# Graph neural network forward pass with edge gathers and layer normalization

A Trainium2 kernel in raw Bass, and a series of changes to it. Each change is traced through the code, then its result is given.

The kernel keeps node features `xs` and accumulators `acc` in SBUF as windows of 128 nodes, and works through them in chunks of `CW` = 7 windows. Edge passes run in rounds of 32 items: the Pool engine gathers rows from DRAM tables by indirect DMA, the tensor engine multiplies them by one-hot matrices into PSUM banks, and the vector engine consumes the products. Between passes, chunk loops apply layer norm and linear layers on the vector, scalar and tensor engines, while the sync engine stores each finished chunk to a table for the next gather. Each engine has its own program, and order between engines inside a block is given by explicit semaphore counts; `Steps` raises a semaphore for each vector step and then waits for that count.

## The inputs

The reference program's inputs, by name, type and shape:

~~~text
x: float32 [12500, 128]
src: int32 [200000]
dst: int32 [200000]
edge_weight: float32 [200000]
node_vec1: float32 [12500, 1]
L0_gnn_W1: float32 [128, 256]
L0_gnn_b1: float32 [256]
L0_gnn_W2: float32 [256, 128]
L0_gnn_b2: float32 [128]
L1_gnn_W: float32 [128, 128]
L1_gnn_b: float32 [128]
L2_gnn_W: float32 [128, 128]
L2_gnn_b: float32 [128]
L3_gnn_Wf: float32 [256, 1]
L3_gnn_bf: float32 [1]
L3_gnn_f_gamma: float32 [1]
L3_gnn_f_beta: float32 [1]
L3_gnn_Wg: float32 [4, 256, 32]
L3_gnn_bg: float32 [4, 32]
L3_gnn_g_gamma: float32 [4, 32]
L3_gnn_g_beta: float32 [4, 32]
L3_gnn_n_gamma: float32 [128]
L3_gnn_n_beta: float32 [128]
~~~

## The kernel

This version passes the check below. Parts that the changes do not touch are left out, as marked.

~~~python
from contextlib import ExitStack
import concourse.bass as bass
import concourse.mybir as mybir
P = 128
F = 128
HALF = 16
BODY = 2 * HALF
CW = 7
ACW = F + 2
PSLOTS = 4
LN_EPS = 1e-5
NORM_EPS = 1e-12
BN_EPS = 1e-5
TINY = 1e-30
class Steps:
    def __init__(self, eng, sem, start, per_round):
        self.eng, self.sem, self.start, self.n, self.per_round = eng, sem, start, 0, per_round
    def __call__(self, ins):
        self.n += 1
        ins.then_inc(self.sem, 1)
        self.eng.wait_ge(self.sem, self.start + self.n)
    def end(self):
        assert self.n == self.per_round, self.n
def gnn_kernel(nc, x, src, dst, edge_weight, node_vec1, L0_W1, L0_b1, L0_W2, L0_b2, L1_W, L1_b, L2_W, L2_b,
               Wf, bf, f_gamma, f_beta, Wg, bg, g_gamma, g_beta, n_gamma, n_beta, out):
    f32, i32, i16 = mybir.dt.float32, mybir.dt.int32, mybir.dt.int16
    ALU, ACT, AX = mybir.AluOpType, mybir.ActivationFunctionType, mybir.AxisListType
    DVE, PE = mybir.EngineType.DVE, mybir.EngineType.PE
    N, E = x.shape[0], src.shape[0]
    HID = L0_W1.shape[1]
    HM = HID // P
    NH, HD = bg.shape
    NW = -(-N // P)
    NT = -(-E // P)
    ROUNDS = -(-(NT + NW) // BODY)
    NI = ROUNDS * BODY
    HALVES = 2 * ROUNDS
    TROWS = NI - NW
    NTAB = NI + BODY
    CHUNKS = NW // CW
    assert CHUNKS * CW == NW and NI % P == 0 and TROWS >= NT
    IG = NI // P
    NPAD = NW * P
    TAIL = N - (NW - 1) * P
    ETAIL = E - (NT - 1) * P
    FAR = 1 << 20
    CC = CW * F
    SCW = F + 1
    ctx = ExitStack()
    with ctx:
        def sb(name, shape, dt=f32):
            return ctx.enter_context(nc.sbuf_tensor(name, shape, dt))
        def sem(name):
            return ctx.enter_context(nc.semaphore(name))
        def dram(name, shape, dt=f32):
            return nc.dram_tensor(name, shape, dt, kind="Internal").ap()
# ... lines 57 to 102 left out
        bank = [ctx.enter_context(nc.psum_tensor(f"bank{b}", [P, 512], f32)) for b in range(8)]
# ... lines 104 to 110 left out
        def dyn(ap, start, n):
            return ap[:, bass.ds(start, n)]
        def windows(ap, w, n=1):
            return ap[:, bass.ds(w, n), 0:F]
        def node_rows(tab, c):
            return tab[bass.ds(c * CW * P, CW * P), :].rearrange("(w p) f -> p w f", p=P)
# ... lines 117 to 120 left out
        def chunk(ap):
            return ap.rearrange("p (w f) -> p w f", f=F)
# ... lines 123 to 153 left out
        SEARCH = 2 * (CW + 1) + 2 * 4
        SEARCHED = 1 + SEARCH * (CHUNKS // 2)
        MERGED = SEARCHED + 7
        with nc.Block() as block:
            @block.gpsimd
            def _(pool):
# ... lines 160 to 177 left out
                with pool.Fori(0, CHUNKS // 2) as i:
                    for b in range(2):
                        pool.wait_ge(s_dve, 1 + SEARCH * i + (b + 1) * (CW + 1))
                        pool.sem_inc(s_act, 1)
                        for k in range(CW):
                            pool.indirect_dma_start(
                                out=found_i[:, b, k, :], out_offset=None, in_=dst_rows,
                                in_offset=bass.IndirectOffsetOnAxis(ap=tile_idx[:, b * CW + k:b * CW + k + 1], axis=0),
                            ).then_inc(gathered[b * CW + k], 16)
                with pool.Fori(0, IG) as g:
                    pool.wait_ge(s_dve, MERGED + 2 * g + 1)
                    pool.sem_inc(s_act, 1)
                    for k, rows_of in enumerate((src_rows, dst_rows, ew_rows)):
                        o = got[:, k, :]
                        pool.indirect_dma_start(
                            out=o if k == 2 else o.bitcast(i32), out_offset=None, in_=rows_of,
                            in_offset=bass.IndirectOffsetOnAxis(ap=tcol, axis=0)).then_inc(gathered[2 * CW + k], 16)
            @block.sync
            def _(sp):
                sp.wait_ge(s_pad, 3)
                full = (NT - 1) * P
                for rows_of, a, pad in ((dst_rows, dst, pads.bitcast(i32)[:, P:2 * P]), (src_rows, src, pads.bitcast(i32)[:, 0:P]),
                                        (ew_rows, edge_weight, pads[:, 0:P])):
                    sp.dma_start(rows_of[0:NT - 1, :], a[0:full].rearrange("(t e) -> t e", e=P)).then_inc(s_rows, 16)
                    sp.dma_start(rows_of[NT - 1:NT, 0:ETAIL], a[full:E].rearrange("(t e) -> t e", t=1)).then_inc(s_rows, 16)
                    if ETAIL < P:
# ... lines 204 to 211 left out
                sp.wait_ge(s_win, 16)
                sp.dma_start(win_tab[:], item_win.rearrange("(o i) -> o i", o=1)).then_inc(s_win, 16)
                sp.wait_ge(s_added, PSLOTS)
                sp.dma_start(dl_rows[NI:NTAB, :], no_dst).then_inc(s_win, 16)
                with sp.Fori(0, IG) as g:
                    sp.wait_ge(s_dlrow, g + 1)
                    sp.sem_inc(s_tick, 1)
                    sp.dma_start(dl_rows[bass.ds(g * P, P), :], got_f[:, 1, :]).then_inc(s_dlout, 16)
                sp.wait_ge(s_win, 48)
                sp.wait_ge(s_dlout, 16 * IG)
            @block.scalar
            def _(act):
                act.wait_ge(s_pad, 3)
                act.dma_start(xs[:, 0:NW - 1, :], x[0:(NW - 1) * P, :].rearrange("(w p) f -> p w f", p=P)).then_inc(s_x, 16)
                act.dma_start(xs[0:TAIL, NW - 1, :], x[(NW - 1) * P:N, :]).then_inc(s_x, 16)
                loads = [
                    (w1[:], L0_W1), (w2[:], L0_W2.rearrange("(m p) f -> p m f", p=P)),
                    (wload[:, 0, :], L1_W), (wload[:, 1, :], L2_W), (b1c[:], L0_b1.rearrange("(m p) -> p m", p=P)),
                    (rows[:, B2, 0:F], L0_b2.rearrange("(o f) -> o f", o=1)),
                    (rows[:, BL1, 0:F], L1_b.rearrange("(o f) -> o f", o=1)),
                    (rows[:, BL2, 0:F], L2_b.rearrange("(o f) -> o f", o=1)),
                    (rows[:, BGF, 0:F], bg.rearrange("(o h) k -> o (h k)", o=1)),
                    (rows[:, BGF, F:SCW], bf.rearrange("(o f) -> o f", o=1)),
                    (rows[:, GAMMA, 0:F], g_gamma.rearrange("(o h) k -> o (h k)", o=1)),
                    (rows[:, GAMMA, F:SCW], f_gamma.rearrange("(o f) -> o f", o=1)),
                    (rows[:, BETA, 0:F], g_beta.rearrange("(o h) k -> o (h k)", o=1)),
                    (rows[:, BETA, F:SCW], f_beta.rearrange("(o f) -> o f", o=1)),
                    (rows[:, NGAMMA, 0:F], n_gamma.rearrange("(o f) -> o f", o=1)),
# ... lines 240 to 255 left out
                nc.scalar.activation(deg_r, deg, ACT.Sqrt).then_inc(s_cnt, 1)
                with act.Fori(0, IG) as g:
                    act.wait_ge(gathered[2 * CW], 16 * g + 16)
                    nc.scalar.copy(got_f[:, 0, :], got[:, 0, :].bitcast(i32)).then_inc(s_kept, 1)
                    act.wait_ge(s_tr, g + 1)
                    nc.scalar.copy(dyn(src_tab, g * P, P), bank[0][:, 0:P])
                    nc.scalar.copy(dyn(ew_tab, g * P, P), bank[0][:, 2 * P:3 * P]).then_inc(s_kept, 1)
            @block.vector
            def _(dve):
                nc.vector.memset(src_tab[:, NI:NTAB], 0)
                nc.vector.memset(dl_tab[:, NI:NTAB], -1.0)
                nc.vector.memset(ew_tab[:, NI:NTAB], 0.0)
                nc.vector.memset(acc[:, :, 0:F], 0.0)
                nc.vector.memset(acc[:, :, F:F + 1], 1.0)
                nc.vector.memset(acc[:, :, F + 1:ACW], 0.0)
                nc.vector.memset(no_dst, -1.0).then_inc(s_added, PSLOTS)
                dve.wait_ge(s_last, 16)
                nc.vector.tensor_copy(last_f, last_i).then_inc(s_lastc, 1)
                for c in range(0, TROWS, 512):
                    n = min(512, TROWS - c)
                    dve.wait_ge(s_lastb, c // 512 + 1)
# ... lines 277 to 307 left out
                step(nc.vector.tensor_tensor(bound[:, 0:NW], bank[5][:, 0:NW], wplus1[:, 0:NW], ALU.add))
                step(nc.vector.tensor_tensor(le, bound[:, 0:NW].unsqueeze(1).to_broadcast([P, IG, NW]),
                                             item_id[:, 0:IG].unsqueeze(2).to_broadcast([P, IG, NW]), ALU.is_le))
                step(nc.vector.tensor_reduce(item_w[:, 0:IG], le, AX.X, ALU.add))
                nc.vector.tensor_scalar(item_w128[:, 0:IG], item_w[:, 0:IG], float(P), None, ALU.mult)
                nc.vector.tensor_scalar(item_off, item_w[:, 0:IG], float(ACW), None, ALU.mult).then_inc(s_wout, 1)
                step(nc.vector.tensor_tensor(item_t, item_id[:, 0:IG], item_w[:, 0:IG], ALU.subtract))
                step.end()
                with dve.Fori(0, IG) as g:
                    step = Steps(dve, s_dve, MERGED + 2 * g, 2)
                    step(nc.vector.tensor_scalar(tcol, dyn(item_t, g, 1), 0, None, ALU.add))
                    dve.wait_ge(gathered[2 * CW + 1], 16 * g + 16)
                    dve.wait_ge(s_dlout, 16 * g)
                    nc.vector.tensor_scalar(got_f[:, 1, :], got[:, 1, :].bitcast(i32), dyn(item_w128, g, 1), None,
                                            ALU.subtract).then_inc(s_dlrow, 1)
                    dve.wait_ge(s_tr, g + 1)
                    dve.wait_ge(gathered[2 * CW + 2], 16 * g + 16)
                    step(nc.vector.tensor_scalar(dyn(dl_tab, g * P, P), bank[1][:, 0:P], 0.0, None, ALU.add))
                    step.end()
                step = Steps(dve, s_dve, MERGED + 2 * IG, 1)
                dve.wait_ge(s_cnt, 1)
                step(nc.vector.reciprocal(dinv[:], deg_r))
            @block.tensor
            def _(pe):
# ... lines 332 to 336 left out
                for c in range(0, TROWS, 512):
                    n = min(512, TROWS - c)
                    nc.tensor.matmul(bank[c // 512][:, 0:n], ones[0:1, :], last_f[:, c:c + n], start=True, stop=True).then_inc(s_lastb, 1)
                pe.wait_ge(s_dve, SEARCHED + 1)
                nc.tensor.matmul(bank[4][:, 0:NW], shift, row_ptr[:, 0:NW], start=True, stop=False)
                nc.tensor.matmul(bank[4][:, 0:NW], wrap, row_ptr[:, 1:NW + 1], start=False, stop=True)
                nc.tensor.matmul(bank[5][:, 0:NW], first, tile_cnt[:, 1:NW + 1], start=True, stop=True).then_inc(s_pe, 1)
                with pe.Fori(0, IG) as g:
                    pe.wait_ge(s_kept, 2 * g + 1)
                    pe.wait_ge(s_dlrow, g + 1)
                    pe.wait_ge(s_dve, MERGED + 2 * g + 1)
                    pe.wait_ge(gathered[2 * CW + 2], 16 * g + 16)
                    nc.tensor.transpose(bank[0][:, 0:P], got_f[:, 0, :], ident[:])
                    nc.tensor.transpose(bank[1][:, 0:P], got_f[:, 1, :], ident[:])
                    nc.tensor.transpose(bank[0][:, 2 * P:3 * P], got[:, 2, :], ident[:]).then_inc(s_tr, 1)
        PSPLIT = [(0, 4), (4, CW)]
        std, rstd = small[:, 0, 0:CW], small[:, 1, 0:CW]
        def layernorm_steps(dve, step, w0, s_root, roots, scale, to, tmp):
            dve.sem_inc(s_tick, 1)
            for k in range(CW):
                last = nc.vector.bn_stats(stats[:, k, :], windows(xs, w0 + k).rearrange("p w f -> p (w f)"))
            step(last)
            dve.sem_inc(s_tick, 1)
            for k in range(CW):
                last = nc.vector.bn_aggr(mv[:, k, :], stats[:, k, :])
            step(last)
            dve.wait_ge(s_root, roots)
            step(nc.vector.reciprocal(rstd, std))
            step(nc.vector.tensor_tensor(rstd, rstd, dyn(scale, w0, CW), ALU.mult))
# ... lines 366 to 370 left out
        LN_STEPS = 6
        def layernorm_root(s_root):
            nc.scalar.activation(std, mv[:, :, 1], ACT.Sqrt, bias=eps_ln[:]).then_inc(s_root, 1)
        def transpose_chunk(of, s_tr):
            for b, (k0, k1) in enumerate(PSPLIT):
                for k in range(k0, k1):
                    last = nc.tensor.transpose(bank[b][:, (k - k0) * F:(k - k0 + 1) * F], of[:, k, :], ident[:])
            last.then_inc(s_tr, 1)
# ... lines 379 to 382 left out
        def linear_chunk(of_t, w, brow, s_lin):
            for b, (k0, k1) in enumerate(PSPLIT):
                for k in range(k0, k1):
                    o = bank[2 + b][:, (k - k0) * F:(k - k0 + 1) * F]
                    nc.tensor.matmul(o, of_t[:, k * F:(k + 1) * F], w, start=True, stop=False)
                    last = nc.tensor.matmul(o, ones[0:1, :], rows[:, brow, 0:F], start=False, stop=True)
            last.then_inc(s_lin, 1)
        def add_linear(step, w0):
            for b, (k0, k1) in enumerate(PSPLIT):
                v = windows(xs, w0 + k0, k1 - k0)
                last = nc.vector.tensor_tensor(v, v, chunk(bank[2 + b][:, 0:(k1 - k0) * F]), ALU.add)
            step(last)
        def store_table(sp, c, s_table):
            sp.sem_inc(s_tick, 1)
            sp.dma_start(node_rows(table, c), windows(acc, c * CW, CW)).then_inc(s_table, 16)
        def stage_indices(h, q):
            nc.scalar.copy(idx_stage[:, h, :], dyn(src_tab, q * HALF, HALF)).then_inc(s_staged, 1)
        def gather_rounds(pool, no, tab, slots):
            with pool.Fori(0, ROUNDS) as i:
                for h in range(2):
                    pool.wait_ge(s_staged, no * (HALVES + 2) + 2 * i + h + 1)
                    pool.sem_inc(s_tick, 1)
                    for u in range(h * HALF, (h + 1) * HALF):
                        pool.indirect_dma_start(
# ... lines 407 to 409 left out
        def item_windows(q, engine):
            _, vals = nc.values_load_multi_w_load_instructions(
                win_tab[0:1, bass.ds(q * HALF, HALF)], engines=[engine], min_val=0, max_val=NW * ACW,
                skip_runtime_bounds_check_because="an item's window is one of the windows")
            return vals
# ... lines 415 to 419 left out
                def _(pool):
                    gather_rounds(pool, no, table, ring_n)
                @block.scalar
                def _(act):
                    stage_indices(0, 0)
                    stage_indices(1, 1)
                    with act.Fori(0, ROUNDS) as i:
                        for h in range(2):
                            act.wait_ge(s_added, PSLOTS + items0 + BODY * i + (h + 1) * HALF)
                            act.sem_inc(s_tick, 1)
                            stage_indices(h, 2 * i + h + 2)
# ... lines 431 to 452 left out
                def _(pe):
                    with pe.Fori(0, ROUNDS) as i:
                        for h in range(2):
                            pe.wait_ge(s_onehot, no * (HALVES + 1) + 2 * i + h + 1)
                            for u in range(h * HALF, (h + 1) * HALF):
                                pe.wait_ge(s_added, items0 + BODY * i + u + 1)
                                pe.wait_ge(gathered[u], 16 * gathers[u] + 16 * i + 16)
                                o = bank[u % PSLOTS]
                                last = nc.tensor.matmul(o[:, 0:F], onehot[:, u, :], ring_n[:, u, :], start=True, stop=True)
                                if count_weights:
                                    last = nc.tensor.matmul(o[:, F:F + 1], onehot[:, u, :], dyn(ew_tab, BODY * i + u, 1),
                                                            start=True, stop=True)
                                last.then_inc(s_prod, 1)
# ... lines 466 to 470 left out
            def _(dve):
                nc.vector.tensor_tensor(deg_r, dinv[:], is_node[:], ALU.mult).then_inc(s_mask, 1)
                dve.wait_ge(s_mask, 1)
                with dve.Fori(0, CHUNKS) as c:
                    step = Steps(dve, s_v, LN_STEPS * c, LN_STEPS)
                    layernorm_steps(dve, step, c * CW, s_root, c + 1, deg_r, windows(acc, c * CW, CW), chunk(work[:, 0, :]))
                    step.end()
            @block.scalar
            def _(act):
                with act.Fori(0, CHUNKS) as c:
                    act.wait_ge(s_v, LN_STEPS * c + 2)
                    layernorm_root(s_root)
            @block.sync
            def _(sp):
                with sp.Fori(0, CHUNKS) as c:
                    sp.wait_ge(s_v, LN_STEPS * (c + 1))
                    store_table(sp, c, s_table)
                sp.wait_ge(s_table, 16 * CHUNKS)
# ... lines 489 to 491 left out
        HC = CC // 2
        with nc.Block() as block:
            @block.vector
            def _(dve):
# ... lines 496 to 502 left out
                with dve.Fori(0, CHUNKS) as c:
                    step = Steps(dve, s_v, 4 + 2 * c, 2)
                    y = chunk(work[:, 0, :])
                    step(nc.vector.tensor_tensor(y, windows(acc, c * CW, CW), over_f(dyn(dinv, c * CW, CW)), ALU.mult))
                    dve.wait_ge(s_lin, c + 1)
                    for b, (k0, k1) in enumerate(PSPLIT):
                        last = nc.vector.tensor_tensor(windows(acc, c * CW + k0, k1 - k0), chunk(bank[6 + b][:, 0:(k1 - k0) * F]),
                                                       over_f(dyn(dinv, c * CW + k0, k1 - k0), k1 - k0), ALU.mult)
                    step(last)
                    step.end()
            @block.tensor
            def _(pe):
                with pe.Fori(0, CHUNKS) as c:
                    pe.wait_ge(s_v, 4 + 2 * c + 1)
                    pe.wait_ge(s_h1, c)
                    transpose_chunk(chunk(work[:, 0, :]), s_tr)
                    pe.wait_ge(s_kept, c + 1)
                    for m in range(HM):
                        for j in range(2):
                            last = nc.tensor.matmul(bank[2 + 2 * m + j][:, 0:HC], w1[:, m * P:(m + 1) * P],
                                                    work[:, 1, j * HC:(j + 1) * HC], start=True, stop=True)
                    last.then_inc(s_hid, 1)
                    pe.wait_ge(s_h1, c + 1)
                    for b, (k0, k1) in enumerate(PSPLIT):
                        for k in range(k0, k1):
                            for m in range(HM):
                                last = nc.tensor.matmul(bank[6 + b][:, (k - k0) * F:(k - k0 + 1) * F],
                                                        work[:, 2 + m, k * F:(k + 1) * F], w2[:, m, :],
                                                        start=(m == 0), stop=(m == HM - 1))
                    last.then_inc(s_lin, 1)
            @block.scalar
            def _(act):
                act.wait_ge(s_v, 1)
                nc.scalar.activation(deg_r, deg, ACT.Sqrt).then_inc(s_root, 1)
                with act.Fori(0, CHUNKS) as c:
                    act.wait_ge(s_tr, c + 1)
                    keep_transposed(work[:, 1, :], s_kept)
                    act.wait_ge(s_hid, c + 1)
                    for m in range(HM):
                        for j in range(2):
                            last = nc.scalar.activation(work[:, 2 + m, j * HC:(j + 1) * HC], bank[2 + 2 * m + j][:, 0:HC],
                                                        ACT.Relu, bias=b1c[:, m:m + 1])
                    last.then_inc(s_h1, 1)
            @block.sync
            def _(sp):
                with sp.Fori(0, CHUNKS) as c:
                    sp.wait_ge(s_v, 4 + 2 * c + 2)
                    store_table(sp, c, s_table)
                sp.wait_ge(s_table, 16 * CHUNKS)
# ... lines 552 to 556 left out
        with nc.Block() as block:
            @block.vector
            def _(dve):
                dve.wait_ge(s_wide, 1)
                step = Steps(dve, s_v, 0, 1)
                step(nc.vector.tensor_copy(wide[:, 0, 0:F], bank[1][:, 0:F]))
                with dve.Fori(0, CHUNKS) as c:
                    step = Steps(dve, s_v, 1 + L1_STEPS * c, L1_STEPS)
                    y, xc = chunk(work[:, 0, :]), windows(xs, c * CW, CW)
                    step(nc.vector.tensor_tensor(y, windows(acc, c * CW, CW), over_f(dyn(dinv, c * CW, CW)), ALU.mult))
                    step(nc.vector.tensor_tensor(y, y, over_w(wide[:, 0, 0:F]), ALU.add))
                    step(nc.vector.tensor_tensor(xc, xc, y, ALU.add))
                    layernorm_steps(dve, step, c * CW, s_root, c + 1, is_node, windows(acc, c * CW, CW), y)
                    step.end()
                dve.wait_ge(s_tot, CHUNKS + 1)
                dve.wait_ge(s_table, 16 * CHUNKS)
                nc.vector.tensor_copy(wide[:, 0, 0:F], bank[0][:, 0:F])
                nc.vector.memset(acc[:, 0:NW // 2, 0:F], 0.0)
            @block.gpsimd
            def _(pool):
                nc.gpsimd.memset(zero_row, 0.0).then_inc(s_zero, 1)
                pool.wait_ge(s_tot, CHUNKS + 1)
                pool.wait_ge(s_table, 16 * CHUNKS)
                nc.gpsimd.memset(acc[:, NW // 2:NW, 0:F], 0.0)
            @block.tensor
            def _(pe):
                nc.tensor.matmul(bank[1][:, 0:F], ones[0:1, :], rows[:, B2, 0:F], start=True, stop=True).then_inc(s_wide, 1)
                pe.wait_ge(s_zero, 1)
                nc.tensor.matmul(bank[0][:, 0:F], ones[:], zero_row, start=True, stop=False, skip_group_check=True)
                with pe.Fori(0, CHUNKS) as c:
                    pe.wait_ge(s_v, 1 + L1_STEPS * (c + 1))
                    for k in range(CW):
                        last = nc.tensor.matmul(bank[0][:, 0:F], ones[:], windows(acc, c * CW + k).rearrange("p w f -> p (w f)"),
                                                start=False, stop=False, skip_group_check=True)
                    last.then_inc(s_tot, 1)
                nc.tensor.matmul(bank[0][:, 0:F], ones[:], zero_row, start=False, stop=True, skip_group_check=True).then_inc(s_tot, 1)
            @block.scalar
            def _(act):
                with act.Fori(0, CHUNKS) as c:
                    act.wait_ge(s_v, 1 + L1_STEPS * c + 3 + 2)
                    layernorm_root(s_root)
            @block.sync
            def _(sp):
                with sp.Fori(0, CHUNKS) as c:
                    sp.wait_ge(s_v, 1 + L1_STEPS * (c + 1))
                    store_table(sp, c, s_table)
                sp.wait_ge(s_table, 16 * CHUNKS)
# ... lines 604 to 628 left out
            def _(pe):
                with pe.Fori(0, CHUNKS) as c:
                    pe.wait_ge(s_v, L2_STEPS * c + 5)
                    transpose_chunk(chunk(work[:, 0, :]), s_tr)
                    pe.wait_ge(s_kept, c + 1)
                    linear_chunk(work[:, 2, :], w_l1[:], BL1, s_lin)
            @block.scalar
            def _(act):
                with act.Fori(0, CHUNKS) as c:
                    act.wait_ge(s_v, L2_STEPS * c + 1)
                    nc.scalar.activation(work[:, 1, :], work[:, 0, :], ACT.Square).then_inc(s_sq, 1)
                    act.wait_ge(s_v, L2_STEPS * c + 2)
                    nc.scalar.activation(norm, sumsq, ACT.Sqrt).then_inc(s_norm, 1)
                    act.wait_ge(s_tr, c + 1)
                    keep_transposed(work[:, 2, :], s_kept)
                    act.wait_ge(s_v, L2_STEPS * c + 6 + 2)
                    layernorm_root(s_root)
            @block.sync
            def _(sp):
                with sp.Fori(0, CHUNKS) as c:
                    sp.wait_ge(s_v, L2_STEPS * (c + 1))
                    store_table(sp, c, s_table)
                sp.wait_ge(s_table, 16 * CHUNKS)
# ... lines 652 to 655 left out
        ZSPLIT = [(k, min(k + 3, CW)) for k in range(0, CW, 3)]
        pstage = ring[:, 0:CW, :]
        with nc.Block() as block:
            @block.vector
            def _(dve):
                with dve.Fori(0, CHUNKS) as c:
                    step = Steps(dve, s_v, L3_STEPS * c, L3_STEPS)
                    y, h, xc = chunk(work[:, 0, :]), chunk(work[:, 2, :]), windows(xs, c * CW, CW)
                    step(nc.vector.tensor_tensor(y, windows(acc, c * CW, CW), over_f(dyn(dinv2, c * CW, CW)), ALU.mult))
                    dve.wait_ge(s_lin, c + 1)
                    add_linear(step, c * CW)
                    layernorm_steps(dve, step, c * CW, s_root, c + 1, is_node, h, y)
                    step(nc.vector.tensor_tensor(xc, xc, h, ALU.add))
                    dve.wait_ge(s_proj, c + 1)
                    for b, (k0, k1) in enumerate(ZSPLIT):
                        last = nc.vector.tensor_scalar(acc[:, bass.ds(c * CW + k0, k1 - k0), 0:SCW],
                                                       bank[5 + b][:, 0:(k1 - k0) * SCW].rearrange("p (w f) -> p w f", f=SCW),
                                                       0.0, None, ALU.add)
                    step(last)
                    step.end()
            @block.tensor
            def _(pe):
                with pe.Fori(0, CHUNKS) as c:
                    pe.wait_ge(s_v, L3_STEPS * c + 1)
                    transpose_chunk(chunk(work[:, 0, :]), s_tr)
                    pe.wait_ge(s_kept, 2 * c + 1)
                    pe.wait_ge(s_pkept, c)
                    linear_chunk(work[:, 1, :], w_l2[:], BL2, s_lin)
                    pe.wait_ge(s_v, L3_STEPS * c + 2 + LN_STEPS)
                    transpose_chunk(chunk(work[:, 2, :]), s_tr)
                    pe.wait_ge(s_kept, 2 * c + 2)
                    for part in range(2):
                        for b, (k0, k1) in enumerate(ZSPLIT):
                            for k in range(k0, k1):
                                last = nc.tensor.matmul(bank[2 + 3 * part + b][:, (k - k0) * SCW:(k - k0 + 1) * SCW],
                                                        work[:, 1, k * F:(k + 1) * F], w_z[:, part, :], start=True, stop=True)
                    last.then_inc(s_proj, 1)
            @block.scalar
            def _(act):
                with act.Fori(0, CHUNKS) as c:
                    act.wait_ge(s_tr, 2 * c + 1)
                    keep_transposed(work[:, 1, :], s_kept)
                    act.wait_ge(s_v, L3_STEPS * c + 2 + 2)
                    layernorm_root(s_root)
                    act.wait_ge(s_tr, 2 * c + 2)
                    keep_transposed(work[:, 1, :], s_kept)
                    act.wait_ge(s_proj, c + 1)
                    act.wait_ge(s_table, 16 * c)
                    for b, (k0, k1) in enumerate(ZSPLIT):
                        nc.scalar.copy(pstage[:, k0:k1, 0:SCW], bank[2 + b][:, 0:(k1 - k0) * SCW].rearrange("p (w f) -> p w f", f=SCW))
                    nc.scalar.copy(pstage[:, :, SCW], dyn(node_w, c * CW, CW)).then_inc(s_pkept, 1)
            @block.sync
            def _(sp):
                with sp.Fori(0, CHUNKS) as c:
                    sp.wait_ge(s_pkept, c + 1)
                    sp.sem_inc(s_tick, 1)
                    sp.dma_start(node_rows(ptable, c), pstage).then_inc(s_table, 16)
                sp.wait_ge(s_table, 16 * CHUNKS)
        s_dl, s_in, s_sq, s_stat, s_zout, s_zero = (sem(n) for n in (
            "z_dst", "z_in_window", "z_square", "z_stat", "z_out", "z_zero"))
        no = 4
        items0 = no * NI
        dl_wide = work[:].rearrange("p a c -> p (a c)")[:, 0:HALF * P]
        onehot_t = onehot[:].rearrange("p (h u) f -> p h (u f)", h=2)
        z_stats = bank[7]
        zero_stats = work[:].rearrange("p a c -> p (a c)")[:, HALF * P:HALF * P + ACW + SCW]
        in_win = sc16[:, 0:2, :]
        low = sc16[:, 2, :]
        with nc.Block() as block:
            @block.gpsimd
            def _(pool):
                nc.gpsimd.memset(zero_stats, 0.0).then_inc(s_zero, 1)
                gather_rounds(pool, no, ptable, ring)
            @block.sync
            def _(sp):
                def load_dst(q):
                    sp.sem_inc(s_tick, 1)
                    sp.dma_start(dl_wide, dl_rows[bass.ds(q * HALF, HALF), :].rearrange("i e -> (i e)").partition_broadcast(P)).then_inc(s_dl, 16)
                load_dst(0)
                with sp.Fori(0, ROUNDS) as i:
                    for h in range(2):
                        q = 2 * i + h
                        sp.wait_ge(s_onehot, no * (HALVES + 1) + q + 1)
                        load_dst(q + 1)
                        sp.wait_ge(s_added, PSLOTS + items0 + (q + 1) * HALF)
                        sp.sem_inc(s_tick, 1)
                        sp.dma_start(zrows[bass.ds(q, 1), :, :].rearrange("o p (u f) -> p (o u) f", f=ACW), zbuf[:, :, 0:ACW]).then_inc(s_zout, 16)
                sp.wait_ge(s_zout, 16 * HALVES)
                sp.wait_ge(s_dl, 16 * (HALVES + 1))
            @block.vector
            def _(dve):
                def build(h, q):
# ... lines 748 to 754 left out
                with dve.Fori(0, ROUNDS) as i:
                    for h in range(2):
# ... lines 757 to 760 left out
                        for u in range(HALF):
# ... lines 762 to 764 left out
                            dve.wait_ge(gathered[s], 16 * gathers[s] + 16 * i + 16)
                            nc.vector.tensor_tensor(zbuf[:, u, 0:ACW], bank[u % PSLOTS][:, 0:ACW], ring[:, s, :], ALU.add).then_inc(s_added, 1)
            @block.tensor
            def _(pe):
                pe.wait_ge(s_zero, 1)
                nc.tensor.matmul(z_stats[0:1, 0:ACW + SCW], ones[:, 0:1], zero_stats, start=True, stop=False, skip_group_check=True)
                def summed(i, h, u):
                    pe.wait_ge(s_sq, BODY * i + h * HALF + u + 1)
                    nc.tensor.matmul(z_stats[0:1, 0:ACW + SCW], in_win[:, h, u:u + 1], zbuf[:, u, :],
                                     start=False, stop=False, skip_group_check=True).then_inc(s_stat, 1)
                with pe.Fori(0, ROUNDS) as i:
                    for h in range(2):
                        pe.wait_ge(s_onehot, no * (HALVES + 1) + 2 * i + h + 1)
                        at = item_windows(2 * i + h, PE)
                        for u in range(HALF):
                            pe.wait_ge(s_added, items0 + BODY * i + h * HALF + u + 1)
                            nc.tensor.matmul(bank[u % PSLOTS][:, 0:ACW], onehot_t[:, h, u * P:(u + 1) * P],
                                             acc_flat[:, bass.ds(at[u], ACW)], start=True, stop=True).then_inc(s_prod, 1)
                            if u >= 2:
                                summed(i, h, u - 2)
# ... lines 785 to 788 left out
            def _(act):
                stage_indices(0, 0)
                stage_indices(1, 1)
                with act.Fori(0, ROUNDS) as i:
                    for h in range(2):
                        for u in range(HALF):
                            act.wait_ge(s_added, PSLOTS + items0 + BODY * i + h * HALF + u + 1)
                            nc.scalar.activation(zbuf[:, u, ACW:ACW + SCW], zbuf[:, u, 0:SCW], ACT.Square).then_inc(s_sq, 1)
                        stage_indices(h, 2 * i + h + 2)
        for u in range(BODY):
# ... lines 799 to 801 left out
        with nc.Block() as block:
            @block.vector
            def _(dve):
# ... lines 805 to 816 left out
                step(nc.vector.tensor_tensor(shift_r, shift_r, rows[:, BETA, :], ALU.add))
                dve.wait_ge(s_wide, 1)
                step(nc.vector.tensor_copy(wide[:, 0:2, :], bank[6][:, 0:2 * SCW].rearrange("p (a f) -> p a f", a=2)))
                step.end()
# ... lines 821 to 823 left out
            def _(pool):
                nc.gpsimd.memset(acc[:, NW // 2:NW + 1, 0:SCW], 0.0)
            @block.scalar
            def _(act):
                act.wait_ge(s_v, 5)
                nc.scalar.activation(var, var, ACT.Sqrt, bias=eps_ln[0:1, :]).then_inc(s_root, 1)
            @block.tensor
            def _(pe):
                pe.wait_ge(s_v, 11)
                nc.tensor.matmul(bank[6][:, 0:2 * SCW], ones[0:1, :], rows[:, RT2:RT3 + 1, :].rearrange("p a f -> p (a f)"),
                                 start=True, stop=True).then_inc(s_wide, 1)
        s_z = [sem(f"msg_z{h}") for h in range(2)]
        s_v, s_scaled, s_th, s_ex, s_t = (sem(n) for n in (
# ... lines 837 to 840 left out
        zn = work[:].rearrange("p a c -> p (a c)")[:, 0:HALF * F].rearrange("p (u f) -> p u f", f=F)
        t = zbuf[:, :, ACW:ACW + F]
        M_STEPS = 5
        oh0 = no * (HALVES + 1)
        with nc.Block() as block:
            @block.sync
            def _(sp):
                def load_z(h, q):
                    sp.sem_inc(s_tick, 1)
                    sp.dma_start(z_in[:, h], zrows[bass.ds(q, 1), :, :].rearrange("o p (u f) -> p (o u) f", f=ACW)).then_inc(s_z[h], 16)
                load_z(0, 0)
                load_z(1, 1)
                with sp.Fori(0, ROUNDS - 1) as i:
                    for h in range(2):
                        sp.wait_ge(s_v, M_STEPS * (2 * i + h) + M_STEPS)
                        sp.wait_ge(s_scaled, 2 * i + h + 1)
                        load_z(h, 2 * i + h + 2)
            @block.gpsimd
            def _(pool):
                with pool.Fori(0, ROUNDS) as i:
                    for h in range(2):
                        pool.wait_ge(s_v, M_STEPS * (2 * i + h))
                        pool.sem_inc(s_tick, 1)
                        pool.wait_ge(s_z[h], 16 * i + 16)
                        nc.gpsimd.tensor_tensor(zn, z_in[:, h, :, 0:F], over_w(wide[:, 0, 0:F], HALF), ALU.mult).then_inc(s_scaled, 1)
            @block.scalar
            def _(act):
                with act.Fori(0, ROUNDS) as i:
                    for h in range(2):
                        q = 2 * i + h
                        act.wait_ge(s_v, M_STEPS * q + 1)
                        nc.scalar.activation(sc16[:, 1, :], sc16[:, 0, :], ACT.Tanh, scale=0.5).then_inc(s_th, 1)
                        act.wait_ge(s_v, M_STEPS * q + 2)
                        nc.scalar.activation(sc16[:, 3, :], sc16[:, 2, :], ACT.Exp, scale=0.5).then_inc(s_ex, 1)
                        act.wait_ge(s_v, M_STEPS * q + 4)
                        nc.scalar.activation(t, zn, ACT.Tanh, scale=0.5).then_inc(s_t, 1)
# ... lines 877 to 905 left out
            def _(pe):
                with pe.Fori(0, ROUNDS) as i:
                    for h in range(2):
                        q = 2 * i + h
                        pe.wait_ge(s_onehot, oh0 + q + 1)
                        pe.wait_ge(s_v, M_STEPS * q + 5)
                        for u in range(HALF):
                            pe.wait_ge(s_added, items0 + BODY * i + h * HALF + u + 1)
                            nc.tensor.matmul(bank[u % PSLOTS][:, 0:SCW], onehot[:, h * HALF + u, :], zbuf[:, u, 0:SCW],
                                             start=True, stop=True).then_inc(s_prod, 1)
        s_v, s_tot, s_sq, s_root, s_wide, s_zero, s_out = (sem(n) for n in (
            "end_steps", "end_total", "end_square", "end_root", "end_wide", "end_zero", "end_out"))
        TOP = CHUNKS * 4
        MID = TOP + 1
        LOW = MID + CHUNKS * 2
        with nc.Block() as block:
            @block.vector
            def _(dve):
# ... lines 924 to 933 left out
                dve.wait_ge(s_tot, CHUNKS + 1)
                step(nc.vector.tensor_scalar(wide[:, 0, 0:F], bank[0][:, 0:F], 1.0 / N, None, ALU.mult))
                with dve.Fori(0, CHUNKS) as c:
                    step = Steps(dve, s_v, MID + 2 * c, 2)
                    hc = windows(acc, c * CW, CW)
                    step(nc.vector.tensor_tensor(hc, hc, over_w(wide[:, 0, 0:F]), ALU.subtract))
                    step(nc.vector.tensor_tensor(hc, hc, over_f(dyn(is_node, c * CW, CW)), ALU.mult))
                    step.end()
                step = Steps(dve, s_v, LOW, 4)
                dve.wait_ge(s_tot, 2 * CHUNKS + 2)
                step(nc.vector.tensor_scalar(wide[:, 1, 0:F], bank[1][:, 0:F], 1.0 / N, None, ALU.mult))
                dve.wait_ge(s_root, 1)
                step(nc.vector.reciprocal(wide[:, 1, 0:F], wide[:, 1, 0:F]))
                dve.wait_ge(s_wide, 1)
                step(nc.vector.tensor_tensor(wide[:, 1, 0:F], wide[:, 1, 0:F], bank[2][:, 0:F], ALU.mult))
                step(nc.vector.tensor_copy(wide[:, 2, 0:F], bank[2][:, F:2 * F]))
                step.end()
                with dve.Fori(0, CHUNKS) as c:
                    step = Steps(dve, s_v, LOW + 4 + 3 * c, 3)
                    hc, xc = windows(acc, c * CW, CW), windows(xs, c * CW, CW)
                    step(nc.vector.tensor_tensor(hc, hc, over_w(wide[:, 1, 0:F]), ALU.mult))
                    step(nc.vector.tensor_tensor(hc, hc, over_w(wide[:, 2, 0:F]), ALU.add))
                    step(nc.vector.tensor_tensor(xc, xc, hc, ALU.add))
                    step.end()
            @block.gpsimd
            def _(pool):
                nc.gpsimd.memset(zero_row, 0.0).then_inc(s_zero, 1)
            @block.scalar
            def _(act):
                with act.Fori(0, CHUNKS) as c:
                    act.wait_ge(s_v, MID + 2 * c + 2)
                    act.sem_inc(s_tick, 1)
                    act.wait_ge(s_tot, CHUNKS + 1 + c)
                    act.sem_inc(s_tick, 1)
                    nc.scalar.activation(chunk(work[:, 0, :]), windows(acc, c * CW, CW), ACT.Square).then_inc(s_sq, 1)
                act.wait_ge(s_v, LOW + 1)
                nc.scalar.activation(wide[:, 1, 0:F], wide[:, 1, 0:F], ACT.Sqrt, bias=eps_ln[:]).then_inc(s_root, 1)
            @block.tensor
            def _(pe):
                for b in range(2):
                    last = nc.tensor.matmul(bank[2][:, b * F:(b + 1) * F], ones[0:1, :], rows[:, NGAMMA + b, 0:F], start=True, stop=True)
                last.then_inc(s_wide, 1)
                pe.wait_ge(s_zero, 1)
                for b in range(2):
                    nc.tensor.matmul(bank[b][:, 0:F], ones[:], zero_row, start=True, stop=False, skip_group_check=True)
                    with pe.Fori(0, CHUNKS) as c:
                        if b == 0:
                            pe.wait_ge(s_v, 4 * c + 4)
                        else:
                            pe.wait_ge(s_sq, c + 1)
                        for k in range(CW):
                            of = windows(acc, c * CW + k).rearrange("p w f -> p (w f)") if b == 0 else work[:, 0, k * F:(k + 1) * F]
                            last = nc.tensor.matmul(bank[b][:, 0:F], ones[:], of, start=False, stop=False, skip_group_check=True)
                        last.then_inc(s_tot, 1)
                    nc.tensor.matmul(bank[b][:, 0:F], ones[:], zero_row, start=False, stop=True, skip_group_check=True).then_inc(s_tot, 1)
            @block.sync
            def _(sp):
                with sp.Fori(0, CHUNKS - 1) as c:
                    sp.wait_ge(s_v, LOW + 4 + 3 * c + 3)
                    sp.sem_inc(s_tick, 1)
                    sp.dma_start(node_rows(out, c), windows(xs, c * CW, CW)).then_inc(s_out, 16)
                sp.wait_ge(s_v, LOW + 4 + 3 * CHUNKS)
                w0 = NW - CW
                sp.dma_start(out[w0 * P:(NW - 1) * P, :].rearrange("(w p) f -> p w f", p=P), xs[:, w0:NW - 1, :]).then_inc(s_out, 16)
                sp.dma_start(out[(NW - 1) * P:N, :], xs[0:TAIL, NW - 1, :]).then_inc(s_out, 16)
                sp.wait_ge(s_out, 16 * (CHUNKS + 1))
_INS = ["x", "src", "dst", "edge_weight", "node_vec1", "L0_gnn_W1", "L0_gnn_b1", "L0_gnn_W2", "L0_gnn_b2", "L1_gnn_W", "L1_gnn_b",
        "L2_gnn_W", "L2_gnn_b", "L3_gnn_Wf", "L3_gnn_bf", "L3_gnn_f_gamma", "L3_gnn_f_beta", "L3_gnn_Wg", "L3_gnn_bg",
        "L3_gnn_g_gamma", "L3_gnn_g_beta", "L3_gnn_n_gamma", "L3_gnn_n_beta"]
def kernel(**inputs):
# ... lines 1004 to 1008 left out
    for name in _INS:
        a = np.ascontiguousarray(inputs[name])
        arrays[f"in_{name}"] = a
        args.append(nc.dram_tensor(f"in_{name}", a.shape, mybir.dt.from_np(a.dtype), kind="ExternalInput").ap())
    out = nc.dram_tensor("out", arrays["in_x"].shape, mybir.dt.float32, kind="ExternalOutput").ap()
# ... lines 1014 to 1017 left out
~~~

## The check

Each version is built for the chip and then run in the instruction-level simulator with its race detector on. The run must end, and the outputs must be finite and agree with the reference within bounds. A version can fail by a data race (a PSUM bank conflict among them), a semaphore race, a deadlock, NaN or inf, wrong values, a read of memory that it has not written, or a refusal by the build. The simulator fills memory that was never written with NaN and refuses most reads of bytes that still belong to an earlier tile.

## Change 1, to the kernel above

~~~diff
--- before.py
+++ after.py
@@ -514,7 +514,6 @@
             def _(pe):
                 with pe.Fori(0, CHUNKS) as c:
                     pe.wait_ge(s_v, 4 + 2 * c + 1)
-                    pe.wait_ge(s_h1, c)
                     transpose_chunk(chunk(work[:, 0, :]), s_tr)
                     pe.wait_ge(s_kept, c + 1)
                     for m in range(HM):
@@ -679,7 +678,7 @@
                     pe.wait_ge(s_v, L3_STEPS * c + 1)
                     transpose_chunk(chunk(work[:, 0, :]), s_tr)
                     pe.wait_ge(s_kept, 2 * c + 1)
-                    pe.wait_ge(s_pkept, c)
+                    pe.wait_ge(s_pkept, c + 1)
                     linear_chunk(work[:, 1, :], w_l2[:], BL2, s_lin)
                     pe.wait_ge(s_v, L3_STEPS * c + 2 + LN_STEPS)
                     transpose_chunk(chunk(work[:, 2, :]), s_tr)
@@ -692,6 +691,7 @@
                     last.then_inc(s_proj, 1)
             @block.scalar
             def _(act):
+                act.sem_inc(s_pkept, 1)
                 with act.Fori(0, CHUNKS) as c:
                     act.wait_ge(s_tr, 2 * c + 1)
                     keep_transposed(work[:, 1, :], s_kept)
~~~

This removes the tensor engine's `s_h1` wait before the first `transpose_chunk` of one block, and in a later block makes `act` raise `s_pkept` once at the start while the tensor engine waits for one more. Two things are to be checked: whether each store of `pstage` to `ptable` starts only after that chunk's copies, and whether `transpose_chunk` still overwrites its banks only after their last reads.

`act.sem_inc(s_pkept, 1)` runs before the loop, so `s_pkept` is 1 with no chunk copied, and it is c + 2 after trip c's last copy. The store's guard is still `sp.wait_ge(s_pkept, c + 1)`, which asks for 1 at c = 0. The sync engine therefore issues its read of `pstage`, which is `ring[:, 0:CW, :]`, on the early increment alone.

On the scalar engine, trip 0 meets `act.wait_ge(s_table, 16 * c)` with the value 0, which demands nothing of that store. Its first copy writes `pstage[:, 0:3, 0:SCW]`, bytes of `ring` that the store reads. Neither is ordered before the other: store c is admitted after c chunks have been copied, where it needs c + 1. This is a data race on `ring`, and `ptable` can receive old contents.

The other place is harmless. Trip c - 1 already passed `pe.wait_ge(s_h1, c + 1)`, whose value there is c, so the removed wait for c was met, and at c = 0 it asked for 0.

Verdict: it fails with a data race.

Result: the version failed with a data race.

~~~text
RaceCondition: Single-core race (core 0)
WRITE(ring) without proper synchronization with prior op READ(ring) that updates l3_table to 16, but this WRITE only waited on l3_table >= 0. The prior op is SDMA packets on HWDGE queue of SP (qSPDynamicHW) engines 0,1,2,3,4,5,6,7,8,9,10,11,12,13,14,15 (#85 on engine 0).
Prior Instruction I-6049 :  SP DMACopy out=[dt.float32@ptable_set:R[SP_tmp_6047][[130, 128], [16640, 7], [1, 130]], R64[SP_bcreg1_lo:SP_bcreg1_hi]] in=[dt.float32@ring_set:[[4160, 128], [130, 7], [1, 130]], R64[SP_bcreg1_lo:SP_bcreg1_hi]] queue=qSPDynamicHW mode=Copy oob_is_err=True cce_op=AluOpType.bypass single_packet=False ant_dge_precooked=True  update:S[l3_table]+=16
[cut]
~~~

## Change 2, to the kernel above

This one passes the check and is taken as given; some later changes start from it.

~~~diff
--- before.py
+++ after.py
@@ -215,7 +215,6 @@
                 sp.dma_start(dl_rows[NI:NTAB, :], no_dst).then_inc(s_win, 16)
                 with sp.Fori(0, IG) as g:
                     sp.wait_ge(s_dlrow, g + 1)
-                    sp.sem_inc(s_tick, 1)
                     sp.dma_start(dl_rows[bass.ds(g * P, P), :], got_f[:, 1, :]).then_inc(s_dlout, 16)
                 sp.wait_ge(s_win, 48)
                 sp.wait_ge(s_dlout, 16 * IG)
~~~

## Change 3, on top of change 2

~~~diff
--- before.py
+++ after.py
@@ -264,9 +264,8 @@
                 nc.vector.memset(src_tab[:, NI:NTAB], 0)
                 nc.vector.memset(dl_tab[:, NI:NTAB], -1.0)
                 nc.vector.memset(ew_tab[:, NI:NTAB], 0.0)
-                nc.vector.memset(acc[:, :, 0:F], 0.0)
+                nc.vector.memset(acc[:], 0.0)
                 nc.vector.memset(acc[:, :, F:F + 1], 1.0)
-                nc.vector.memset(acc[:, :, F + 1:ACW], 0.0)
                 nc.vector.memset(no_dst, -1.0).then_inc(s_added, PSLOTS)
                 dve.wait_ge(s_last, 16)
                 nc.vector.tensor_copy(last_f, last_i).then_inc(s_lastc, 1)
~~~

This replaces the two zero memsets of `acc`, over columns `0:F` and `F + 1:ACW`, by one over all of `acc`, followed by the memset of column `F` to 1.0. Two things are to be checked: whether the two memsets that now write column `F` are ordered so that 1.0 remains, and whether all of `acc` is set before the first read that `s_added` admits.

`ACW` is `F + 2` = 130. In the version it starts from, the three memsets of `acc` cover columns 0 to 127, column 128 and column 129, so no element is written twice. Now `nc.vector.memset(acc[:], 0.0)` writes all 130 columns, and `nc.vector.memset(acc[:, :, F:F + 1], 1.0)` writes column 128 again.

Between these two lines there is no `then_inc` and no `wait_ge`; the first increment after them is on the `no_dst` memset. Both run on the vector engine, but the Trainium skill's VectorE page says that the drain between two instructions is a start-to-start gap and not a data-visibility fence. Program order alone therefore does not establish that the zeros of column 128 have landed before the ones are written. The second write of `acc` is unsynchronized with the first, which is a data race, and a late zero would erase the 1.0.

The second place loses no coverage: `acc[:]` includes columns 0 to 127 and 129, and the `s_added` increment keeps its position. The unordered pair on column `F` decides.

Verdict: it fails with a data race.

Result: the version failed with a data race.

~~~text
RaceCondition: Single-core race (core 0)
WRITE(acc) without proper synchronization with prior op WRITE(acc) which is DVE instruction #4, but this WRITE is only synchronized with DVE instructions through #0.
Prior Instruction I-270 : DVE Memset out=[dt.float32@acc_set:[[12870, 128], [1, 12870]]] mode=Const constant=0 
Current Instruction I-271 : DVE Memset out=[dt.float32@acc_set+128:[[12870, 128], [130, 99]]] mode=Const constant=1065353216 
~~~

## Change 4, to the kernel above

~~~diff
--- before.py
+++ after.py
@@ -194,6 +194,7 @@
                             in_offset=bass.IndirectOffsetOnAxis(ap=tcol, axis=0)).then_inc(gathered[2 * CW + k], 16)
             @block.sync
             def _(sp):
+                sp.sem_inc(s_dlout, 16)
                 sp.wait_ge(s_pad, 3)
                 full = (NT - 1) * P
                 for rows_of, a, pad in ((dst_rows, dst, pads.bitcast(i32)[:, P:2 * P]), (src_rows, src, pads.bitcast(i32)[:, 0:P]),
@@ -218,7 +219,7 @@
                     sp.sem_inc(s_tick, 1)
                     sp.dma_start(dl_rows[bass.ds(g * P, P), :], got_f[:, 1, :]).then_inc(s_dlout, 16)
                 sp.wait_ge(s_win, 48)
-                sp.wait_ge(s_dlout, 16 * IG)
+                sp.wait_ge(s_dlout, 16 * IG + 16)
             @block.scalar
             def _(act):
                 act.wait_ge(s_pad, 3)
@@ -317,7 +318,7 @@
                     step = Steps(dve, s_dve, MERGED + 2 * g, 2)
                     step(nc.vector.tensor_scalar(tcol, dyn(item_t, g, 1), 0, None, ALU.add))
                     dve.wait_ge(gathered[2 * CW + 1], 16 * g + 16)
-                    dve.wait_ge(s_dlout, 16 * g)
+                    dve.wait_ge(s_dlout, 16 * g + 16)
                     nc.vector.tensor_scalar(got_f[:, 1, :], got[:, 1, :].bitcast(i32), dyn(item_w128, g, 1), None,
                                             ALU.subtract).then_inc(s_dlrow, 1)
                     dve.wait_ge(s_tr, g + 1)
@@ -853,6 +854,7 @@
                 with sp.Fori(0, ROUNDS - 1) as i:
                     for h in range(2):
                         sp.wait_ge(s_v, M_STEPS * (2 * i + h) + M_STEPS)
+                        sp.sem_inc(s_tick, 1)
                         sp.wait_ge(s_scaled, 2 * i + h + 1)
                         load_z(h, 2 * i + h + 2)
             @block.gpsimd
~~~

This raises `s_dlout` by 16 at the start of the sync engine's program, adds 16 to two waits on it, and adds an `s_tick` increment between two waits before `load_z`. Two things are to be checked: whether `got_f[:, 1, :]` is rewritten only after its previous store to `dl_rows` has landed, and whether `load_z` refills `z_in` only after both waits, on `s_v` and `s_scaled`.

`sp.sem_inc(s_dlout, 16)` is the first instruction of the sync engine's program, ahead of every wait there, so nothing can hold it back. Each store adds 16 more. Before write g the vector engine waits for `16 * g + 16`; at that time only stores 0 to g - 1 can have been issued, because store g waits for `s_dlrow` at g + 1, which write g itself raises. The largest possible count is then 16 + 16 * g, so the wait passes only when all g stores have landed. At g = 0 the initial 16 suffices and no store is needed. The closing wait, `16 * IG + 16`, likewise requires all `IG` stores.

In the later loop the sync engine waits for `s_v` at `M_STEPS * (2 * i + h) + M_STEPS`, raises `s_tick`, waits for `s_scaled` at `2 * i + h + 1`, and then calls `load_z`. The increment is one more sequencer operation between two waits and releases neither. The refill of `z_in[:, h]` is still dispatched behind both counts, and Pool's read of that half is the operation that raises `s_scaled`.

Verdict: it passes the check.

Result: the version passed the check.

## Change 5, on top of change 2

~~~diff
--- before.py
+++ after.py
@@ -351,11 +351,9 @@
         PSPLIT = [(0, 4), (4, CW)]
         std, rstd = small[:, 0, 0:CW], small[:, 1, 0:CW]
         def layernorm_steps(dve, step, w0, s_root, roots, scale, to, tmp):
-            dve.sem_inc(s_tick, 1)
             for k in range(CW):
                 last = nc.vector.bn_stats(stats[:, k, :], windows(xs, w0 + k).rearrange("p w f -> p (w f)"))
             step(last)
-            dve.sem_inc(s_tick, 1)
             for k in range(CW):
                 last = nc.vector.bn_aggr(mv[:, k, :], stats[:, k, :])
             step(last)
@@ -392,7 +390,6 @@
                 last = nc.vector.tensor_tensor(v, v, chunk(bank[2 + b][:, 0:(k1 - k0) * F]), ALU.add)
             step(last)
         def store_table(sp, c, s_table):
-            sp.sem_inc(s_tick, 1)
             sp.dma_start(node_rows(table, c), windows(acc, c * CW, CW)).then_inc(s_table, 16)
         def stage_indices(h, q):
             nc.scalar.copy(idx_stage[:, h, :], dyn(src_tab, q * HALF, HALF)).then_inc(s_staged, 1)
@@ -707,7 +704,6 @@
             def _(sp):
                 with sp.Fori(0, CHUNKS) as c:
                     sp.wait_ge(s_pkept, c + 1)
-                    sp.sem_inc(s_tick, 1)
                     sp.dma_start(node_rows(ptable, c), pstage).then_inc(s_table, 16)
                 sp.wait_ge(s_table, 16 * CHUNKS)
         s_dl, s_in, s_sq, s_stat, s_zout, s_zero = (sem(n) for n in (
@@ -728,7 +724,6 @@
             @block.sync
             def _(sp):
                 def load_dst(q):
-                    sp.sem_inc(s_tick, 1)
                     sp.dma_start(dl_wide, dl_rows[bass.ds(q * HALF, HALF), :].rearrange("i e -> (i e)").partition_broadcast(P)).then_inc(s_dl, 16)
                 load_dst(0)
                 with sp.Fori(0, ROUNDS) as i:
@@ -737,7 +732,6 @@
                         sp.wait_ge(s_onehot, no * (HALVES + 1) + q + 1)
                         load_dst(q + 1)
                         sp.wait_ge(s_added, PSLOTS + items0 + (q + 1) * HALF)
-                        sp.sem_inc(s_tick, 1)
                         sp.dma_start(zrows[bass.ds(q, 1), :, :].rearrange("o p (u f) -> p (o u) f", f=ACW), zbuf[:, :, 0:ACW]).then_inc(s_zout, 16)
                 sp.wait_ge(s_zout, 16 * HALVES)
                 sp.wait_ge(s_dl, 16 * (HALVES + 1))
@@ -845,7 +839,6 @@
             @block.sync
             def _(sp):
                 def load_z(h, q):
-                    sp.sem_inc(s_tick, 1)
                     sp.dma_start(z_in[:, h], zrows[bass.ds(q, 1), :, :].rearrange("o p (u f) -> p (o u) f", f=ACW)).then_inc(s_z[h], 16)
                 load_z(0, 0)
                 load_z(1, 1)
@@ -945,7 +938,7 @@
                 step(nc.vector.reciprocal(wide[:, 1, 0:F], wide[:, 1, 0:F]))
                 dve.wait_ge(s_wide, 1)
                 step(nc.vector.tensor_tensor(wide[:, 1, 0:F], wide[:, 1, 0:F], bank[2][:, 0:F], ALU.mult))
-                step(nc.vector.tensor_copy(wide[:, 2, 0:F], bank[2][:, F:2 * F]))
+                step(nc.vector.tensor_copy(wide[:, 2, 0:F], bank[2][:, SCW:SCW + F]))
                 step.end()
                 with dve.Fori(0, CHUNKS) as c:
                     step = Steps(dve, s_v, LOW + 4 + 3 * c, 3)
@@ -969,9 +962,8 @@
                 nc.scalar.activation(wide[:, 1, 0:F], wide[:, 1, 0:F], ACT.Sqrt, bias=eps_ln[:]).then_inc(s_root, 1)
             @block.tensor
             def _(pe):
-                for b in range(2):
-                    last = nc.tensor.matmul(bank[2][:, b * F:(b + 1) * F], ones[0:1, :], rows[:, NGAMMA + b, 0:F], start=True, stop=True)
-                last.then_inc(s_wide, 1)
+                nc.tensor.matmul(bank[2][:, 0:2 * SCW], ones[0:1, :], rows[:, NGAMMA:NBETA + 1, :].rearrange("p a f -> p (a f)"),
+                                 start=True, stop=True).then_inc(s_wide, 1)
                 pe.wait_ge(s_zero, 1)
                 for b in range(2):
                     nc.tensor.matmul(bank[b][:, 0:F], ones[:], zero_row, start=True, stop=False, skip_group_check=True)
@@ -989,7 +981,6 @@
             def _(sp):
                 with sp.Fori(0, CHUNKS - 1) as c:
                     sp.wait_ge(s_v, LOW + 4 + 3 * c + 3)
-                    sp.sem_inc(s_tick, 1)
                     sp.dma_start(node_rows(out, c), windows(xs, c * CW, CW)).then_inc(s_out, 16)
                 sp.wait_ge(s_v, LOW + 4 + 3 * CHUNKS)
                 w0 = NW - CW
~~~

This removes `s_tick` increments from `layernorm_steps` and several DMA sites, and forms the `NGAMMA` and `NBETA` broadcasts in `bank[2]` with one matmul of width `2 * SCW`. Two things are to be checked: whether each instruction behind a removed increment stays ordered by its remaining waits, and whether every element of `rows[:, NGAMMA:NBETA + 1, :]` is written before the matmul reads it.

In `layernorm_steps`, the seven `bn_stats` end in `step(last)`, and `Steps` attaches an increment and then waits for it, so `bn_aggr` remains behind that wait. The DMA sites keep their own waits: `s_v` before each printed `store_table` call, `s_pkept` before the `ptable` store, `s_added` before the `zrows` store. The first place holds.

A row of `rows` has `SCW` = `F + 1` = 129 elements. The load `(rows[:, NGAMMA, 0:F], n_gamma.rearrange("(o f) -> o f", o=1))` puts all of `n_gamma` into elements 0 to 127. The earlier matmuls read just `rows[:, NGAMMA + b, 0:F]`. The new one reads `rows[:, NGAMMA:NBETA + 1, :]`, 2 * 129 = 258 elements, which includes element 128 of the `NGAMMA` row. That load does not reach it, so the matmul reads part of `rows` that was never written.

On a chip the stray value would reach only its own output column. The vector engine reads `bank[2]` at 0 to 127 and at 129 to 256, so column 128 is dropped there; the simulator's rule on unwritten memory is what is broken.

Verdict: it reads memory that it has not written, or goes out of bounds.

Result: the version read memory that it had not written, or went out of bounds.

~~~text
RuntimeError: Attempt to read data for sbuf tensor rows (id: 33) accessed memory that's partially uninitialized
~~~
